# A change to a kernel

A Trainium2 kernel in Tile. Each change is traced through the code before it is run; then its result is given, and at the end why.

## The inputs

From the reference program:

~~~python
kernel_name = 'mk_seq_postln_d1_jaxref_r4_eec7fc'
_drawn_inputs = setup_inputs
def setup_inputs(seed: int=0):
    np.random.seed(seed)
    _w = jnp.asarray
    def _L0_attn_setup():
        import jax, jax.numpy as jnp
        import numpy as np
        B, T, C = (2, 512, 256)
        N_HEAD = 16
        HEAD_DIM = C // N_HEAD
        ATTN_MODE = 'local'
        LOCAL_ATTN_CTX = 64
        def build_mask(n, attn_mode, local_attn_ctx):
            i = jnp.arange(n)[:, None]
            j = jnp.arange(n)[None, :]
            causal = j <= i
            if attn_mode == 'all':
                return causal
            if attn_mode == 'local':
                return causal & (j >= i - local_attn_ctx)
            if attn_mode == 'strided':
                return causal & (j % local_attn_ctx == 0)
            raise ValueError(attn_mode)
        key = jax.random.key(seed)
        k1, k2, k3 = jax.random.split(key, 3)
        s = 0.02
        return {'x': jax.random.normal(k1, (B, T, C), dtype=jnp.float32), 'W_attn': jax.random.normal(k2, (C, 3 * C), dtype=jnp.float32) * s, 'b_attn': jnp.zeros((3 * C,), dtype=jnp.float32), 'W_proj': jax.random.normal(k3, (C, C), dtype=jnp.float32) * s, 'b_proj': jnp.zeros((C,), dtype=jnp.float32)}
    _L0_attn_in = _L0_attn_setup()
    def _L0_ffn_setup():
        import jax, jax.numpy as jnp
        import numpy as np
        LN_EPS = 1e-12
        key = jax.random.key(seed)
        ks = jax.random.split(key, 8)
        B, S, H, I, E = (4, 512, 256, 1024, 8)
        sH = 1.0 / np.sqrt(H)
        sI = 1.0 / np.sqrt(I)
        return {'hidden_states': jax.random.normal(ks[0], (B, S, H), dtype=jnp.float32), 'Wr': jax.random.uniform(ks[1], (E, H), jnp.float32, -sH, sH), 'W1': jax.random.uniform(ks[2], (E, H, I), jnp.float32, -sH, sH), 'b1': jax.random.uniform(ks[3], (E, I), jnp.float32, -sH, sH), 'Wo': jax.random.uniform(ks[4], (I, H), jnp.float32, -sI, sI), 'bo': jax.random.uniform(ks[5], (H,), jnp.float32, -sI, sI), 'gamma': jnp.ones((H,), jnp.float32), 'beta': jnp.zeros((H,), jnp.float32)}
    _L0_ffn_in = _L0_ffn_setup()
    _d = {'L0_attn_x': _L0_attn_in['x'], 'L0_attn_W_attn': _L0_attn_in['W_attn'], 'L0_attn_b_attn': _L0_attn_in['b_attn'], 'L0_attn_W_proj': _L0_attn_in['W_proj'], 'L0_attn_b_proj': _L0_attn_in['b_proj'], 'L0_ffn_Wr': _L0_ffn_in['Wr'], 'L0_ffn_W1': _L0_ffn_in['W1'], 'L0_ffn_b1': _L0_ffn_in['b1'], 'L0_ffn_Wo': _L0_ffn_in['Wo'], 'L0_ffn_bo': _L0_ffn_in['bo'], 'L0_ffn_gamma': _L0_ffn_in['gamma'], 'L0_ffn_beta': _L0_ffn_in['beta']}
    _x0 = _d['L0_attn_x']
    _d['L0_attn_x'] = jax.random.normal(jax.random.fold_in(jax.random.key(seed), 1), (2, 2048, 256), dtype=_x0.dtype)
    del _x0
    return _d
def setup_inputs(seed=0):
    import zlib
    import numpy as np
    out = dict(_drawn_inputs(seed))
    spreads = {'L0_attn_b_attn': (0.0, 0.1),
     'L0_attn_b_proj': (0.0, 0.1),
     'L0_ffn_gamma': (1.0, 0.2),
     'L0_ffn_beta': (0.0, 0.1)}
    factors = {'L0_attn_W_attn': 3.177, 'L0_ffn_b1': 8.0, 'L0_ffn_bo': 5.907}
    for name, (base, spread) in spreads.items():
        noise = np.random.default_rng([zlib.crc32(name.encode()), seed]).standard_normal(out[name].shape)
        drawn = base * np.exp(spread * noise) if base else spread * noise
        out[name] = jnp.asarray(drawn.astype(out[name].dtype))
    for name, factor in factors.items():
        out[name] = (out[name] * factor).astype(out[name].dtype)
    return out
~~~

## The kernel

This version passes the check below.

~~~python
from contextlib import ExitStack
import concourse.bass as bass
import concourse.tile as tile
from concourse import mybir
from concourse.bass import ds, ts
from concourse.masks import make_identity
from concourse._compat import with_exitstack
F32 = mybir.dt.float32
BF16 = mybir.dt.bfloat16
I32 = mybir.dt.int32
AF = mybir.ActivationFunctionType
ALU = mybir.AluOpType
AX = mybir.AxisListType
P = 128
CTX = 64
HD = 16
CH = 512
TPC = CH // P
NEG = -1.0e30
LN_EPS_BLOCK = 1e-5
LN_EPS_FFN = 1e-12
@with_exitstack
def kernel_body(
    ctx: ExitStack,
    tc: tile.TileContext,
    x: bass.AP,
    w_attn: bass.AP,
    b_attn: bass.AP,
    w_proj: bass.AP,
    b_proj: bass.AP,
    wr: bass.AP,
    w1: bass.AP,
    b1: bass.AP,
    wo: bass.AP,
    bo: bass.AP,
    gamma: bass.AP,
    beta: bass.AP,
    out: bass.AP,
):
    nc = tc.nc
    B, T, C = x.shape
    E, _, FF = w1.shape
    KC = C // P
    NH = C // HD
    NT = B * T // P
    TPB = T // P
    NF = FF // P
    NB = (B * T - E) // P + E
    GB = 3
    assert NB % GB == 0 and C == 256 and NH == 16
    xf = x.rearrange("b t c -> (b t) c")
    of = out.rearrange("b t c -> (b t) c")
    const = ctx.enter_context(tc.tile_pool(name="const", bufs=1))
    wpool = ctx.enter_context(tc.tile_pool(name="wpool", bufs=1))
    dram = ctx.enter_context(tc.tile_pool(name="dram", bufs=1, space=bass.MemoryType.DRAM))
    x1_d = dram.tile([B * T, C], F32, name="x1_d")
    ident = const.tile([P, P], F32, name="ident")
    make_identity(nc, ident)
    ident_b = const.tile([P, P], BF16, name="ident_b")
    nc.vector.tensor_copy(ident_b, ident)
    eps_block = const.tile([P, 1], F32, name="eps_block")
    nc.gpsimd.memset(eps_block, LN_EPS_BLOCK)
    eps_ffn = const.tile([P, 1], F32, name="eps_ffn")
    nc.gpsimd.memset(eps_ffn, LN_EPS_FFN)
    minus_half = const.tile([P, 1], F32, name="minus_half")
    nc.gpsimd.memset(minus_half, -0.5)
    logits = const.tile([P, NT, E], F32, name="logits")
    wrT = wpool.tile([P, KC, E], F32, name="wrT")
    def layernorm_scale(pool, mv, n, eps, name):
        sd = pool.tile([P, n], F32, tag="sd", name=f"sd_{name}")
        nc.scalar.activation(sd, mv[:, :, 1], AF.Sqrt, bias=eps, scale=1.0)
        rs = pool.tile([P, n], F32, tag="rs", name=f"rs_{name}")
        nc.vector.reciprocal(rs, sd)
        return rs
    with ExitStack() as att:
        aw = att.enter_context(tc.tile_pool(name="aw", bufs=1))
        xp = att.enter_context(tc.tile_pool(name="xp", bufs=2))
        p2 = att.enter_context(tc.tile_pool(name="p2", bufs=2))
        small = att.enter_context(tc.tile_pool(name="small", bufs=4))
        ps_s = att.enter_context(tc.tile_pool(name="ps_s", bufs=1, space=bass.MemoryType.PSUM))
        ps_t = att.enter_context(tc.tile_pool(name="ps_t", bufs=2, space=bass.MemoryType.PSUM))
        ps_m = att.enter_context(tc.tile_pool(name="ps_m", bufs=2, space=bass.MemoryType.PSUM))
        def psum(name):
            return ps_m.tile([P, 512], F32, tag="pm", name=name)
        def load_x(c):
            xt = xp.tile([P, TPC, C], F32, tag="xt", name=f"xt_{c}")
            nc.sync.dma_start(
                out=xt, in_=xf[ts(c, CH), :].rearrange("(j p) c -> p j c", p=P)
            )
            return xt
        xts = {0: load_x(0)}
        wa = aw.tile([P, KC, 3 * C], F32, name="wa")
        wav = w_attn.rearrange("(k p) f -> p k f", p=P)
        nc.sync.dma_start(out=wa[:, :, 0 : 2 * C], in_=wav[:, :, 0 : 2 * C])
        nc.sync.dma_start(out=wa[:, :, 2 * C : 3 * C], in_=wav[:, :, 2 * C : 3 * C])
        bst = aw.tile([3 * KC, P], F32, name="bst")
        nc.sync.dma_start(out=bst, in_=b_attn.rearrange("(g p) -> g p", p=P))
        wpj = aw.tile([P, KC, C], F32, name="wpj")
        nc.sync.dma_start(out=wpj, in_=w_proj.rearrange("(k p) f -> p k f", p=P))
        bv_bc = aw.tile([P, C], F32, name="bv_bc")
        nc.sync.dma_start(out=bv_bc, in_=b_attn[2 * C : 3 * C].partition_broadcast(P))
        bp_bc = aw.tile([P, C], F32, name="bp_bc")
        nc.sync.dma_start(out=bp_bc, in_=b_proj.partition_broadcast(P))
        wrs = aw.tile([E, C], F32, name="wrs")
        nc.sync.dma_start(out=wrs, in_=wr)
        bqkv = aw.tile([P, 3 * KC], F32, name="bqkv")
        pb = psum("pb")
        nc.tensor.transpose(pb[:, 0 : 3 * KC], bst, ident[0 : 3 * KC, 0 : 3 * KC])
        nc.vector.tensor_copy(bqkv, pb[:, 0 : 3 * KC])
        for k in range(KC):
            pw = psum(f"pw_{k}")
            nc.tensor.transpose(pw[:, 0:E], wrs[:, ts(k, P)], ident[0:E, 0:E])
            nc.vector.tensor_copy(wrT[:, k, :], pw[:, 0:E])
        par_i = aw.tile([P, 1], I32, name="par_i")
        nc.gpsimd.iota(par_i, pattern=[[0, 1]], base=0, channel_multiplier=1)
        nc.vector.tensor_scalar(par_i, par_i, HD, None, ALU.bitwise_and)
        par_f = aw.tile([P, 1], F32, name="par_f")
        nc.vector.tensor_copy(par_f, par_i)
        half = aw.tile([P, 2], F32, name="half")
        unit = HD**-0.5 / HD
        nc.vector.tensor_scalar(half[:, 0:1], par_f, -unit, HD**-0.5, ALU.mult, ALU.add)
        nc.vector.tensor_scalar(half[:, 1:2], par_f, unit, None, ALU.mult)
        bq1 = aw.tile([P, KC], F32, name="bq1")
        nc.vector.tensor_scalar(bq1, bqkv[:, 0:KC], half[:, 1:2], None, ALU.mult)
        low, high = slice(0, CTX), slice(CTX, P)
        row63 = aw.tile([P, 2], F32, name="row63")
        row_i = aw.tile([P, 1], I32, name="row_i")
        off_i = aw.tile([P, P], I32, name="off_i")
        lag_i = aw.tile([P, 2, CTX], I32, name="lag_i")
        for part in (low, high):
            nc.gpsimd.iota(row_i[part], pattern=[[0, 1]], base=0, channel_multiplier=1)
            nc.gpsimd.iota(off_i[part], pattern=[[1, P]], base=0, channel_multiplier=-1)
            nc.gpsimd.iota(lag_i[part], pattern=[[0, 2], [1, CTX]], base=0, channel_multiplier=-1)
        nc.vector.tensor_copy(row63[:, 0:1], row_i)
        nc.vector.tensor_scalar(row63[:, 0:1], row63[:, 0:1], CTX - 1.0, None, ALU.is_equal)
        nc.vector.tensor_scalar(row63[:, 1:2], row63[:, 0:1], -1.0, 1.0, ALU.mult, ALU.add)
        off = aw.tile([P, P], F32, name="off")
        nc.vector.tensor_copy(off, off_i)
        lag = aw.tile([P, P], F32, name="lag")
        nc.vector.tensor_copy(lag, lag_i.rearrange("p a q -> p (a q)"))
        nc.vector.tensor_scalar(lag, lag, 0.0, row63[:, 0:1], ALU.is_gt, ALU.max)
        m_a = aw.tile([P, P], BF16, name="m_a")
        nc.vector.tensor_scalar(m_a, lag, NEG, None, ALU.mult)
        one = aw.tile([P, P], F32, name="one")
        nc.vector.tensor_scalar(one, off, 0.0, row63[:, 1:2], ALU.is_equal, ALU.mult)
        two = aw.tile([P, P], F32, name="two")
        nc.vector.tensor_scalar(two, off, CTX + 1.0, None, ALU.is_equal)
        nc.vector.tensor_tensor(one, one, two, ALU.subtract)
        nc.vector.tensor_scalar(two, off, 1.5, row63[:, 0:1], ALU.is_gt, ALU.mult)
        nc.vector.tensor_tensor(one, one, two, ALU.add)
        m_b = aw.tile([P, 4, P], BF16, name="m_b")
        nc.vector.tensor_copy(m_b, one.unsqueeze(1).to_broadcast([P, 4, P]))
        m_b = m_b.rearrange("p h c -> p (h c)")
        late = aw.tile([P, P], F32, name="late")
        nc.vector.tensor_scalar(late, off, float(CTX), NEG, ALU.is_gt, ALU.mult)
        nc.vector.tensor_scalar(off, off, 0.0, NEG, ALU.is_lt, ALU.mult)
        nc.vector.tensor_tensor(off, off, late, ALU.add)
        nc.vector.memset(off[low, 0:CTX], NEG)
        m_first = aw.tile([P, 4, P], BF16, name="m_first")
        nc.vector.tensor_copy(m_first, off.unsqueeze(1).to_broadcast([P, 4, P]))
        m_first = m_first.rearrange("p h c -> p (h c)")
        qs, ks, vs, vh, xbs, xTs, x1s, x1Ts, pxs = {}, {}, {}, {}, {}, {}, {}, {}, {}
        banks, probs, maxes, sums, pTs, pas, rTs, avs = {}, {}, {}, {}, {}, {}, {}, {}
        def project(c, piece, part):
            pm = psum(f"pj_{c}_{piece}_{part}")
            if piece == 0:
                for j in range(TPC):
                    nc.tensor.transpose(pm[:, ts(j, P)], xts[c][:, j, ts(part, P)], ident)
            elif piece in (1, 2):
                f = (piece - 1) * KC + part
                for k in range(KC):
                    nc.tensor.matmul(
                        pm, lhsT=wa[:, k, ts(f, P)], rhs=xTs[c][:, k, :],
                        start=(k == 0), stop=(k == KC - 1),
                    )
            else:
                for a in range(2):
                    for k in range(KC):
                        nc.tensor.matmul(
                            pm[:, ts(a, C)],
                            lhsT=xTs[c][:, k, ts(2 * part + a, P)],
                            rhs=wa[:, k, 2 * C : 3 * C],
                            start=(k == 0), stop=(k == KC - 1),
                        )
            pxs[c, piece, part] = pm
        def prepare(c, piece):
            first = c % (TPB // TPC) == 0
            if piece == 0:
                if c + 1 < B * T // CH:
                    xts[c + 1] = load_x(c + 1)
                xTs[c] = p2.tile([P, KC, CH], F32, tag="xT", name=f"xT_{c}")
                xbs[c] = xp.tile([P, TPC, C], F32, tag="xb", name=f"xb_{c}")
            elif piece == 1:
                qs[c] = p2.tile([P, KC, 2, CH], F32, tag="q", name=f"q_{c}")
            elif piece == 2:
                ks[c] = p2.tile([P, KC, CTX + CH], F32, tag="k", name=f"k_{c}")
                if first:
                    nc.gpsimd.memset(ks[c][:, :, 0:CTX], 0.0)
                else:
                    nc.gpsimd.tensor_copy(ks[c][:, :, 0:CTX], ks[c - 1][:, :, CH : CH + CTX])
            else:
                vs[c] = p2.tile([P, TPC, NH // 2, 3, HD], F32, tag="v", name=f"v_{c}")
                nc.gpsimd.memset(vs[c][:, :, :, 1, :].rearrange("p j m d -> p (j m) d"), 0.0)
                vh[c] = p2.tile([P, TPC, NH // 2, 3, HD], F32, tag="h", name=f"h_{c}")
                if first:
                    nc.gpsimd.memset(vh[c][0:CTX, 0].rearrange("p m s d -> p (m s d)"), 0.0)
        def keep(c, piece, part):
            pm = pxs.pop((c, piece, part))
            if piece == 0:
                if part == 0:
                    nc.vector.tensor_copy(xTs[c][:, part, :], pm)
                else:
                    nc.scalar.copy(xTs[c][:, part, :], pm)
            elif piece == 1:
                nc.scalar.activation(
                    qs[c][:, part, 1, :], pm, AF.Identity,
                    bias=bq1[:, part : part + 1], scale=half[:, 1:2],
                )
                nc.vector.tensor_scalar(
                    qs[c][:, part, 0, :], pm, bqkv[:, part : part + 1], half[:, 0:1],
                    ALU.add, ALU.mult,
                )
            elif piece == 2:
                f = KC + part
                if part == 0:
                    nc.vector.tensor_scalar(
                        ks[c][:, part, CTX : CTX + CH], pm, bqkv[:, f : f + 1], None, ALU.add
                    )
                else:
                    nc.scalar.activation(
                        ks[c][:, part, CTX : CTX + CH], pm, AF.Identity,
                        bias=bqkv[:, f : f + 1], scale=1.0,
                    )
            else:
                for a in range(2):
                    nc.vector.tensor_tensor(
                        vs[c][:, 2 * part + a, :, 0::2, :],
                        pm[:, ts(a, C)].rearrange("p (m s d) -> p m s d", s=2, d=HD),
                        bv_bc.rearrange("p (m s d) -> p m s d", s=2, d=HD),
                        ALU.add,
                    )
                if part == 1:
                    v, h = vs[c], vh[c]
                    row = "p j m s d -> p j (m s d)"
                    if c % (TPB // TPC) > 0:
                        nc.sync.dma_start(
                            out=h[low, 0].rearrange("p m s d -> p (m s d)"),
                            in_=vs[c - 1][high, TPC - 1].rearrange("p m s d -> p (m s d)"),
                        )
                    nc.sync.dma_start(
                        out=h[low, 1:TPC].rearrange(row), in_=v[high, 0 : TPC - 1].rearrange(row)
                    )
                    nc.sync.dma_start(out=h[high].rearrange(row), in_=v[low].rearrange(row))
        def scores(i, pair):
            c, j = divmod(i, TPC)
            if pair == 0:
                banks[i] = {}
            for r in (2 * pair, 2 * pair + 1):
                sc = ps_s.tile([P, 4, P], F32, tag=f"s{r}", name=f"s_{i}_{r}")
                banks[i][r] = sc
                rows = (low, high)[r % 2]
                nc.tensor.matmul(
                    sc.rearrange("p h c -> p (h c)"),
                    lhsT=ident_b if i % TPB == 0 else m_a[rows],
                    rhs=m_first if i % TPB == 0 else m_b[rows],
                    start=True, stop=False,
                )
            for g in range(KC):
                for o in range(2):
                    for a in range(2):
                        for r in (2 * pair, 2 * pair + 1):
                            rows = slice(32 * r, 32 * r + 32)
                            t0 = j * P + a * CTX
                            nc.tensor.matmul(
                                banks[i][r][a * CTX : (a + 1) * CTX, 2 * g + o, :],
                                lhsT=qs[c][rows, g, o, t0 : t0 + CTX],
                                rhs=ks[c][rows, g, t0 : t0 + P],
                                start=False,
                                stop=(g == KC - 1 and o == 1),
                            )
        def row_max(i, r):
            if r == 0:
                probs[i] = p2.tile([P, 4, 4, P], F32, tag="pr", name=f"pr_{i}", bufs=3)
                maxes[i] = small.tile([P, 4, 4], F32, tag="nm", name=f"nm_{i}")
            nc.vector.tensor_reduce(maxes[i][:, r, :], banks[i][r], AX.X, ALU.max, negate=True)
        def exps(i, r):
            for x in range(4):
                nc.scalar.activation(
                    probs[i][:, r, x, :], banks[i][r][:, x, :], AF.Exp,
                    bias=maxes[i][:, r, x : x + 1], scale=1.0,
                )
        def fold(i, pair):
            pr = probs[i]
            if pair == 0:
                sums[i] = p2.tile([P, NH, P // 2], F32, tag="fd", name=f"fd_{i}")
            fd = sums[i]
            two = slice(2 * pair, 2 * pair + 2)
            nc.gpsimd.tensor_tensor(
                fd[:, 8 * pair : 8 * pair + 8, :],
                pr[:, two, :, 0:CTX].rearrange("p r x c -> p (r x) c"),
                pr[:, two, :, CTX:P].rearrange("p r x c -> p (r x) c"), ALU.add,
            )
            if pair == 1:
                n = P // 4
                while n >= 8:
                    nc.gpsimd.tensor_tensor(
                        fd[:, :, 0:n], fd[:, :, 0:n], fd[:, :, n : 2 * n], ALU.add
                    )
                    n //= 2
        def inverse(i):
            sm = small.tile([P, NH], F32, tag="sm", name=f"sm_{i}")
            nc.vector.tensor_reduce(sm, sums.pop(i)[:, :, 0:8], AX.X, ALU.add)
            ri = small.tile([P, NH], F32, tag="ri", name=f"ri_{i}")
            nc.vector.reciprocal(ri, sm)
            rw = p2.tile([P, KC, 4, 2, HD], F32, tag="rw", name=f"rw_{i}")
            nc.gpsimd.tensor_copy(
                rw.rearrange("p g r o d -> p r g o d"),
                ri.rearrange("p (r g o) -> p r g o", r=4, g=KC).unsqueeze(4).to_broadcast(
                    [P, 4, KC, 2, HD]
                ),
            )
            rTs[i] = rw
        def turn(i, r):
            if r == 0:
                pTs[i] = p2.tile([P, 4, 4, P], F32, tag="pT", name=f"pT_{i}")
            pt = ps_t.tile([P, 4, P], F32, tag="pt", name=f"pt_{i}_{r}")
            for x in range(4):
                nc.tensor.transpose(pt[:, x, :], probs[i][:, r, x, :], ident)
            if r == 0:
                nc.scalar.copy(pTs[i][:, r], pt)
            else:
                nc.vector.tensor_copy(pTs[i][:, r], pt)
        def weigh(i):
            c, j = divmod(i, TPC)
            pT = pTs.pop(i)
            pa = psum(f"pa_{i}")
            values = [t[c][:, j].rearrange("p m s d -> p m (s d)") for t in (vh, vs)]
            for g in range(KC):
                for a in range(2):
                    for o in range(2):
                        for r in range(4):
                            nc.tensor.matmul(
                                pa[32 * r : 32 * r + 32, g * P + a * CTX : g * P + (a + 1) * CTX],
                                lhsT=values[a][:, 4 * g + r, o * HD : o * HD + 32],
                                rhs=pT[:, r, 2 * g + o, a * CTX : (a + 1) * CTX],
                                start=(o == 0), stop=(o == 1),
                            )
            pas[i] = pa
        def turn_inverse(i):
            pt = ps_t.tile([P, 4, P], F32, tag="pt", name=f"pr1_{i}")
            rw = rTs.pop(i).rearrange("p g r o d -> p g (r o d)")
            for g in range(KC):
                nc.tensor.transpose(pt[:, g, :], rw[:, g, :], ident)
            rT = p2.tile([P, KC * P], F32, tag="rT", name=f"rT_{i}")
            nc.scalar.copy(rT, pt[:, 0:KC, :].rearrange("p g t -> p (g t)"))
            rTs[i] = rT
        def normalise(i):
            av = p2.tile([P, KC * P], F32, tag="av", name=f"av_{i}")
            nc.vector.tensor_tensor(av, pas.pop(i)[:, 0:C], rTs.pop(i), ALU.mult)
            avs[i] = av
        def join(i):
            c, j = divmod(i, TPC)
            av = avs.pop(i)
            py = psum(f"py_{i}")
            for k in range(KC):
                nc.tensor.matmul(
                    py[:, 0:C], lhsT=av[:, ts(k, P)], rhs=wpj[:, k, :],
                    start=(k == 0), stop=(k == KC - 1),
                )
            s = xbs[c][:, j, :]
            nc.vector.tensor_tensor(s, py[:, 0:C], s, ALU.add)
            st = small.tile([P, 6], F32, tag="st", name=f"st_{i}")
            mv = small.tile([P, 2], F32, tag="mv", name=f"mv_{i}")
            nc.vector.bn_stats(st, s)
            nc.vector.bn_aggr(mv, st)
            maxes[i] = mv
        def norm(i):
            c, j = divmod(i, TPC)
            mv = maxes.pop(i)
            rs = small.tile([P, 1], F32, tag="rs", name=f"rs_{i}")
            nc.gpsimd.tensor_tensor(rs, mv[:, 1:2], eps_block, ALU.add)
            nc.gpsimd.tensor_tensor(rs, rs, minus_half, ALU.pow)
            x1 = xp.tile([P, C], F32, tag="x1", name=f"x1_{i}", bufs=4)
            nc.gpsimd.tensor_scalar(
                x1, xbs[c][:, j, :], mv[:, 0:1], rs, ALU.subtract, ALU.mult
            )
            nc.sync.dma_start(out=x1_d[ts(i, P), :], in_=x1)
            x1s[i] = x1
        def turn_x1(i):
            c, j = divmod(i, TPC)
            if j == 0:
                x1Ts[c] = p2.tile([P, TPC, KC, P], F32, tag="x1T", name=f"x1T_{c}")
            pt = ps_t.tile([P, 4, P], F32, tag="pt", name=f"px1_{i}")
            x1 = x1s.pop(i)
            for k in range(KC):
                nc.tensor.transpose(pt[:, k, :], x1[:, ts(k, P)], ident)
            nc.scalar.copy(x1Ts[c][:, j], pt[:, 0:KC, :])
        def route(c):
            pl = psum(f"pl_{c}")
            for j in range(TPC):
                for k in range(KC):
                    nc.tensor.matmul(
                        pl[:, j * E : (j + 1) * E], lhsT=x1Ts[c][:, j, k, :], rhs=wrT[:, k, :],
                        start=(k == 0), stop=(k == KC - 1),
                    )
            nc.vector.tensor_copy(
                logits[:, c * TPC : (c + 1) * TPC, :].rearrange("p j e -> p (j e)"),
                pl[:, 0 : TPC * E],
            )
        ET = mybir.EngineType
        att.enter_context(
            tc.manual_schedule(engines={ET.PE, ET.DVE, ET.Activation, ET.Pool, ET.SP})
        )
        def add_bias(c):
            nc.gpsimd.tensor_tensor(
                xbs[c], xts[c], bp_bc.unsqueeze(1).to_broadcast([P, TPC, C]), ALU.add
            )
        for n in range(4):
            prepare(0, n)
            for part in range(2):
                project(0, n, part)
                keep(0, n, part)
        add_bias(0)
        for i in range(NT + 4):
            t = i if i < NT else None
            u = i - 1 if 0 <= i - 1 < NT else None
            c, piece = i // TPC + 1, i % TPC
            more = c < NT // TPC
            if more:
                prepare(c, piece)
            if u is not None:
                turn(u, 0)
                turn(u, 1)
            if t is not None:
                scores(t, 0)
                row_max(t, 0)
                exps(t, 0)
                row_max(t, 1)
                scores(t, 1)
            if u is not None:
                fold(u, 1)
                turn(u, 2)
                turn(u, 3)
            if t is not None:
                exps(t, 1)
                row_max(t, 2)
                row_max(t, 3)
            if more:
                project(c, piece, 0)
                keep(c, piece, 0)
            if t is not None:
                exps(t, 2)
            if u is not None:
                inverse(u)
                weigh(u)
                turn_inverse(u)
            if 0 <= i - 3 < NT:
                turn_x1(i - 3)
            if more:
                project(c, piece, 1)
            if u is not None:
                normalise(u)
            if t is not None:
                exps(t, 3)
            if more:
                keep(c, piece, 1)
            if u is not None:
                join(u)
            if 0 <= i - 2 < NT:
                norm(i - 2)
            if t is not None:
                fold(t, 0)
            if more and piece == 1:
                add_bias(c)
            if i >= 3 and (i - 3) % TPC == TPC - 1:
                route((i - 3) // TPC)
    ps_sc = ctx.enter_context(tc.tile_pool(name="ps_sc", bufs=2, space=bass.MemoryType.PSUM))
    ps_1 = ctx.enter_context(tc.tile_pool(name="ps_1", bufs=4, space=bass.MemoryType.PSUM))
    def psum(name):
        return ps_1.tile([P, 512], F32, tag="ps", name=name)
    def psum2(name):
        return ps_sc.tile([P, 2, 512], F32, tag="sc", name=name)
    fw = ctx.enter_context(tc.tile_pool(name="fw", bufs=1))
    b1_rows = fw.tile([E * NF, P], F32, name="b1_rows")
    nc.sync.dma_start(out=b1_rows, in_=b1.rearrange("e (f p) -> (e f) p", p=P))
    b1T = fw.tile([P, E, NF], F32, name="b1T")
    p_b1 = psum("p_b1")
    nc.tensor.transpose(p_b1[:, 0 : E * NF], b1_rows, ident[0 : E * NF, 0 : E * NF])
    nc.vector.tensor_copy(b1T.rearrange("p e f -> p (e f)"), p_b1[:, 0 : E * NF])
    wo_sb = fw.tile([P, NF, C], F32, name="wo_sb")
    nc.sync.dma_start(out=wo_sb, in_=wo.rearrange("(k p) f -> p k f", p=P))
    bo_bc = fw.tile([P, C], F32, name="bo_bc")
    nc.sync.dma_start(out=bo_bc, in_=bo.partition_broadcast(P))
    ga_bc = fw.tile([P, C], F32, name="ga_bc")
    nc.sync.dma_start(out=ga_bc, in_=gamma.partition_broadcast(P))
    be_bc = fw.tile([P, C], F32, name="be_bc")
    nc.sync.dma_start(out=be_bc, in_=beta.partition_broadcast(P))
    g_idx = fw.tile([P, NB], I32, name="g_idx")
    s_idx = fw.tile([P, NB], I32, name="s_idx")
    eid = fw.tile([P, NB], I32, name="eid")
    with tc.tile_pool(name="rt", bufs=1) as rt, tc.tile_pool(name="rt2", bufs=3) as rt2:
        def iota(shape, pattern, base, cm, name):
            ti = rt.tile(shape, I32, name=f"{name}_i")
            nc.gpsimd.iota(ti, pattern=pattern, base=base, channel_multiplier=cm)
            tf = rt.tile(shape, F32, name=f"{name}_f")
            nc.vector.tensor_copy(tf, ti)
            return tf
        e_rank = iota([P, E], [[-1, E]], E, 0, "e_rank")
        col = iota([P, P], [[1, P]], 0, 0, "col")
        tile128 = iota([P, NT], [[P, NT]], 0, 0, "tile128")
        tok1 = iota([P, NT], [[P, NT]], 1, 1, "tok1")
        before = rt.tile([P, P], BF16, name="before")
        nc.gpsimd.memset(before, 1.0)
        nc.gpsimd.affine_select(
            out=before, in_=before, pattern=[[1, P]], compare_op=ALU.is_gt,
            fill=0.0, base=0, channel_multiplier=-1,
        )
        ones = rt.tile([P, P], BF16, name="ones")
        nc.gpsimd.memset(ones, 1.0)
        go_on = rt.tile([P, E, NT], F32, name="go_on")
        nc.gpsimd.memset(go_on, 1.0)
        nc.gpsimd.memset(go_on[:, :, 0:1], 0.0)
        one_e = rt.tile([P, E], F32, name="one_e")
        nc.gpsimd.memset(one_e, 1.0)
        top = rt.tile([P, NT], F32, name="top")
        nc.vector.tensor_reduce(top, logits, AX.X, ALU.max)
        eq = rt.tile([P, NT, E], F32, name="eq")
        nc.vector.tensor_tensor(
            eq, logits, top.unsqueeze(2).to_broadcast([P, NT, E]), ALU.is_equal
        )
        nc.vector.tensor_tensor(
            eq, eq, e_rank.unsqueeze(1).to_broadcast([P, NT, E]), ALU.mult
        )
        nc.vector.tensor_reduce(top, eq, AX.X, ALU.max)
        oh = rt.tile([P, NT, E], BF16, name="oh")
        nc.vector.tensor_tensor(
            oh, eq, top.unsqueeze(2).to_broadcast([P, NT, E]), ALU.is_equal
        )
        ohf = oh.rearrange("p t e -> p (t e)")
        p_rank = psum("p_rank")
        nc.tensor.matmul(p_rank[:, 0 : NT * E], lhsT=before, rhs=ohf, start=True, stop=True)
        p_cnt = psum("p_cnt")
        nc.tensor.matmul(p_cnt[:, 0 : NT * E], lhsT=ones, rhs=ohf, start=True, stop=True)
        cnt = rt.tile([P, E, NT], F32, name="cnt")
        nc.vector.tensor_copy(cnt, p_cnt[:, 0 : NT * E].rearrange("p (t e) -> p e t", e=E))
        upto = rt.tile([P, E, NT], F32, name="upto")
        nc.vector.tensor_tensor_scan(
            upto.rearrange("p e t -> p (e t)"),
            go_on.rearrange("p e t -> p (e t)"),
            cnt.rearrange("p e t -> p (e t)"),
            0.0, ALU.mult, ALU.add,
        )
        more = rt.tile([P, E, NT], F32, name="more")
        nc.vector.tensor_tensor(
            more,
            upto[:, :, NT - 1 : NT].to_broadcast([P, E, NT]),
            tile128.unsqueeze(1).to_broadcast([P, E, NT]),
            ALU.is_gt,
        )
        nblk = rt.tile([P, E], F32, name="nblk")
        nc.vector.tensor_reduce(nblk, more, AX.X, ALU.add)
        bend = rt.tile([P, E], F32, name="bend")
        nc.vector.tensor_tensor_scan(bend, one_e, nblk, 0.0, ALU.mult, ALU.add)
        base = rt.tile([P, E], F32, name="base")
        nc.vector.tensor_tensor(base, bend, nblk, ALU.subtract)
        nc.vector.tensor_scalar(base, base, float(P), None, ALU.mult)
        nc.vector.tensor_tensor(upto, upto, cnt, ALU.subtract)
        nc.vector.tensor_tensor(
            upto, upto, base.unsqueeze(2).to_broadcast([P, E, NT]), ALU.add
        )
        place = rt.tile([P, NT, E], F32, name="place")
        nc.vector.tensor_tensor(
            place,
            p_rank[:, 0 : NT * E].rearrange("p (t e) -> p t e", e=E),
            upto.rearrange("p e t -> p t e"),
            ALU.add,
        )
        nc.vector.tensor_tensor(place, place, oh, ALU.mult)
        pos = rt.tile([P, NT], F32, name="pos")
        nc.vector.tensor_reduce(pos, place, AX.X, ALU.add)
        pos_i = rt.tile([P, NT], I32, name="pos_i")
        nc.vector.tensor_copy(pos_i, pos)
        lo_i = rt.tile([P, NT], I32, name="lo_i")
        nc.vector.tensor_scalar(lo_i, pos_i, P - 1, None, ALU.bitwise_and)
        hi_i = rt.tile([P, NT], I32, name="hi_i")
        nc.vector.tensor_scalar(hi_i, pos_i, 7, None, ALU.logical_shift_right)
        lo = rt.tile([P, NT], F32, name="lo")
        nc.vector.tensor_copy(lo, lo_i)
        hi = rt.tile([P, NT], F32, name="hi")
        nc.vector.tensor_copy(hi, hi_i)
        done = rt.tile([P, NB, E], F32, name="done")
        nc.vector.tensor_tensor(
            done,
            bend.unsqueeze(1).to_broadcast([P, NB, E]),
            col[:, 0:NB].unsqueeze(2).to_broadcast([P, NB, E]),
            ALU.is_le,
        )
        eidf = rt.tile([P, NB], F32, name="eidf")
        nc.vector.tensor_reduce(eidf, done, AX.X, ALU.add)
        nc.vector.tensor_scalar(eidf, eidf, float(E - 1), None, ALU.min)
        nc.vector.tensor_copy(eid, eidf)
        p_tok = psum("p_tok")
        for t in range(NT):
            row = rt2.tile([P, P], F32, tag="row", name=f"row_{t}")
            nc.vector.tensor_scalar(row, col, lo[:, t : t + 1], None, ALU.is_equal)
            blk = rt2.tile([P, NB], F32, tag="blk", name=f"blk_{t}")
            nc.vector.tensor_scalar(
                blk, col[:, 0:NB], hi[:, t : t + 1], tok1[:, t : t + 1],
                ALU.is_equal, ALU.mult,
            )
            nc.tensor.matmul(
                p_tok[:, 0:NB], lhsT=row, rhs=blk, start=(t == 0), stop=(t == NT - 1)
            )
        tokf = rt.tile([P, NB], F32, name="tokf")
        nc.vector.tensor_scalar(tokf, p_tok[:, 0:NB], -1.0, None, ALU.add)
        away = rt.tile([P, NB], F32, name="away")
        nc.vector.tensor_scalar(away, tokf, 0.0, float(2 * B * T), ALU.is_lt, ALU.mult)
        nc.vector.tensor_tensor(away, away, tokf, ALU.add)
        nc.vector.tensor_copy(s_idx, away)
        nc.vector.tensor_scalar(tokf, tokf, 0.0, None, ALU.max)
        nc.vector.tensor_copy(g_idx, tokf)
    f2 = ctx.enter_context(tc.tile_pool(name="f2", bufs=2))
    f3 = ctx.enter_context(tc.tile_pool(name="f3", bufs=3))
    f6 = ctx.enter_context(tc.tile_pool(name="f6", bufs=6))
    fs = ctx.enter_context(tc.tile_pool(name="fs", bufs=4))
    xgs, wbs, bcs, xTs, gTs, pys = {}, {}, {}, {}, {}, {}
    xbos, xbes = {}, {}
    def gather(b):
        xg = f6.tile([P, C], F32, tag="xg", name=f"xg_{b}")
        nc.gpsimd.indirect_dma_start(
            out=xg,
            out_offset=None,
            in_=x1_d[:, :],
            in_offset=bass.IndirectOffsetOnAxis(ap=g_idx[:, b : b + 1], axis=0),
        )
        xgs[b] = xg
    def load_weights(b):
        e_sp = nc.sync.value_load(eid[0:1, b : b + 1], min_val=0, max_val=E - 1)
        wb = f3.tile([P, KC, FF], F32, tag="wb", name=f"wb_{b}")
        nc.sync.dma_start(
            out=wb, in_=w1[ds(e_sp, 1), :, :].rearrange("e (k p) f -> p (e k) f", p=P)
        )
        wbs[b] = wb
    def load_bias(b):
        e_dve = nc.vector.value_load(eid[0:1, b : b + 1], min_val=0, max_val=E - 1)
        bc = fs.tile([P, NF], F32, tag="bc", name=f"bc_{b}")
        nc.vector.tensor_copy(bc, b1T[:, ds(e_dve, 1), :].rearrange("p e f -> p (e f)"))
        bcs[b] = bc
    def residuals(b):
        xbos[b] = fs.tile([P, C], F32, tag="xbo", name=f"xbo_{b}")
        nc.gpsimd.tensor_tensor(xbos[b], xgs[b], bo_bc, ALU.add)
        xbes[b] = fs.tile([P, C], F32, tag="xbe", name=f"xbe_{b}")
        nc.gpsimd.tensor_tensor(xbes[b], xgs[b], be_bc, ALU.add)
    def turn_in(b):
        px = psum(f"pg_{b}")
        for k in range(KC):
            nc.tensor.transpose(px[:, ts(k, P)], xgs[b][:, ts(k, P)], ident)
        xT = f3.tile([P, KC, P], F32, tag="xgT", name=f"xgT_{b}")
        xTs[b] = px, xT
    def keep_turned(b):
        px, xT = xTs[b]
        nc.vector.tensor_copy(xT.rearrange("p k t -> p (k t)"), px[:, 0:C])
    def first_layer(b, h):
        if h == 0:
            gTs[b] = psum2(f"ph_{b}"), f2.tile([P, NF, P], F32, tag="gT", name=f"gT_{b}")
        ph, _ = gTs[b]
        wb, xT = wbs[b], xTs[b][1]
        for f in range(h * NF // 2, (h + 1) * NF // 2):
            for k in range(KC):
                nc.tensor.matmul(
                    ph[:, h, ts(f % (NF // 2), P)],
                    lhsT=wb[:, k, ts(f, P)], rhs=xT[:, k, :],
                    start=(k == 0), stop=(k == KC - 1),
                )
    def gelus(b, h):
        ph, gT = gTs[b]
        for f in range(h * NF // 2, (h + 1) * NF // 2):
            nc.scalar.activation(
                gT[:, f, :], ph[:, h, ts(f % (NF // 2), P)], AF.Gelu,
                bias=bcs[b][:, f : f + 1], scale=1.0,
            )
    def second_layer(b):
        gT = gTs.pop(b)[1]
        py = psum(f"py2_{b}")
        for f in range(NF):
            nc.tensor.matmul(
                py[:, 0:C], lhsT=gT[:, f, :], rhs=wo_sb[:, f, :],
                start=(f == 0), stop=(f == NF - 1),
            )
        pys[b] = py
    def stats(v, eps, name):
        st = fs.tile([P, 6], F32, tag=f"st{name[0]}", name=f"st_{name}")
        mv = fs.tile([P, 2], F32, tag=f"mv{name[0]}", name=f"mv_{name}")
        nc.vector.bn_stats(st, v)
        nc.vector.bn_aggr(mv, st)
        rs = fs.tile([P, 1], F32, tag=f"rs{name[0]}", name=f"rs_{name}")
        nc.gpsimd.tensor_tensor(rs, mv[:, 1:2], eps, ALU.add)
        nc.gpsimd.tensor_tensor(rs, rs, minus_half, ALU.pow)
        return mv, rs
    def finish_block(b):
        y = f3.tile([P, C], F32, tag="y", name=f"y_{b}")
        nc.vector.tensor_tensor(y, pys.pop(b)[:, 0:C], xbos.pop(b), ALU.add)
        mv, rs = stats(y, eps_ffn, f"b{b}")
        yield
        nc.vector.scalar_tensor_tensor(y, y, mv[:, 0:1], ga_bc, ALU.subtract, ALU.mult)
        nc.vector.scalar_tensor_tensor(y, y, rs, xbes.pop(b), ALU.mult, ALU.add)
        yield
        mv, rs = stats(y, eps_block, f"c{b}")
        yield
        res = f3.tile([P, C], F32, tag="res", name=f"res_{b}")
        nc.vector.tensor_scalar(res, y, mv[:, 0:1], rs, ALU.subtract, ALU.mult)
        nc.gpsimd.indirect_dma_start(
            out=of[:, :],
            out_offset=bass.IndirectOffsetOnAxis(ap=s_idx[:, b : b + 1], axis=0),
            in_=res,
            in_offset=None,
            bounds_check=B * T - 1,
            oob_is_err=False,
        )
        yield
    ET = mybir.EngineType
    with tc.manual_schedule(engines={ET.PE, ET.DVE, ET.Activation, ET.Pool}):
        for b in range(3):
            load_weights(b)
            load_bias(b)
        for b in range(4):
            gather(b)
        for b in range(2):
            turn_in(b)
            keep_turned(b)
        residuals(0)
        for h in range(2):
            first_layer(0, h)
            gelus(0, h)
        for b in range(NB + 1):
            last = finish_block(b - 1) if b > 0 else iter(())
            if b + 4 < NB:
                gather(b + 4)
            next(last, None)
            if b + 1 < NB:
                first_layer(b + 1, 0)
                gelus(b + 1, 0)
                residuals(b + 1)
            next(last, None)
            if b + 3 < NB:
                load_weights(b + 3)
                load_bias(b + 3)
            next(last, None)
            if b + 1 < NB:
                first_layer(b + 1, 1)
                gelus(b + 1, 1)
            if b + 2 < NB:
                turn_in(b + 2)
                keep_turned(b + 2)
            next(last, None)
            if b < NB:
                second_layer(b)
_INS = [
    "L0_attn_x", "L0_attn_W_attn", "L0_attn_b_attn", "L0_attn_W_proj", "L0_attn_b_proj",
    "L0_ffn_Wr", "L0_ffn_W1", "L0_ffn_b1", "L0_ffn_Wo", "L0_ffn_bo", "L0_ffn_gamma", "L0_ffn_beta",
]
_OUTS = [((2, 2048, 256), "float32")]
def kernel(**inputs):
    import numpy as _np
    import concourse.bacc as _bacc
    import concourse.tile as _tile
    from concourse import mybir as _mybir
    from concourse.bass_utils import run_bass_kernel_spmd as _run
    nc = _bacc.Bacc("TRN2", target_bir_lowering=False, num_devices=1)
    arrays, args = {}, []
    for name in _INS:
        a = _np.ascontiguousarray(inputs[name])
        arrays[f"in_{name}_dram"] = a
        args.append(nc.dram_tensor(f"in_{name}_dram", a.shape, _mybir.dt.from_np(a.dtype), kind="ExternalInput").ap())
    for i, (shape, dtype) in enumerate(_OUTS):
        dt = _mybir.dt.from_np(_np.dtype(dtype))
        args.append(nc.dram_tensor(f"out_{i}_dram", shape, dt, kind="ExternalOutput").ap())
    with _tile.TileContext(nc) as tc:
        kernel_body(tc, *args)
    r = _run(nc, [arrays], core_ids=[0])
    got = tuple(r.results[0][f"out_{i}_dram"] for i in range(len(_OUTS)))
    return got[0]
~~~

## The check

Each version is built for the chip and then run in the instruction-level simulator with its race detector on. The run must end, and the outputs must be finite and agree with the reference within bounds. A version can fail by a data race, a semaphore race, a deadlock, NaN or inf, wrong values, a read of memory that it has not written, or a refusal by the build. The simulator fills memory that was never written with NaN and refuses most reads of bytes that still belong to an earlier tile. Tile gives a tile its slot at its first write; tiles of one tag take their slots in the order in which the code first writes them, while other ready work may be reordered; a deadlock over slots is found when the kernel is built.

## Change 1, to the kernel above

~~~diff
--- before.py
+++ after.py
@@ -160,7 +160,7 @@
         nc.vector.tensor_copy(m_first, off.unsqueeze(1).to_broadcast([P, 4, P]))
         m_first = m_first.rearrange("p h c -> p (h c)")
         qs, ks, vs, vh, xbs, xTs, x1s, x1Ts, pxs = {}, {}, {}, {}, {}, {}, {}, {}, {}
-        banks, probs, maxes, sums, pTs, pas, rTs, avs = {}, {}, {}, {}, {}, {}, {}, {}
+        pts, banks, probs, maxes, sums, pTs, pas, rTs, avs, norms = [{} for _ in range(10)]
         def project(c, piece, part):
             pm = psum(f"pj_{c}_{piece}_{part}")
             if piece == 0:
@@ -251,11 +251,10 @@
                         out=h[low, 1:TPC].rearrange(row), in_=v[high, 0 : TPC - 1].rearrange(row)
                     )
                     nc.sync.dma_start(out=h[high].rearrange(row), in_=v[low].rearrange(row))
-        def scores(i, pair):
+        def scores(i):
             c, j = divmod(i, TPC)
-            if pair == 0:
-                banks[i] = {}
-            for r in (2 * pair, 2 * pair + 1):
+            banks[i] = {}
+            for r in range(4):
                 sc = ps_s.tile([P, 4, P], F32, tag=f"s{r}", name=f"s_{i}_{r}")
                 banks[i][r] = sc
                 rows = (low, high)[r % 2]
@@ -267,9 +266,9 @@
                 )
             for g in range(KC):
                 for o in range(2):
-                    for a in range(2):
-                        for r in (2 * pair, 2 * pair + 1):
-                            rows = slice(32 * r, 32 * r + 32)
+                    for r in range(4):
+                        rows = slice(32 * r, 32 * r + 32)
+                        for a in range(2):
                             t0 = j * P + a * CTX
                             nc.tensor.matmul(
                                 banks[i][r][a * CTX : (a + 1) * CTX, 2 * g + o, :],
@@ -326,7 +325,10 @@
             pt = ps_t.tile([P, 4, P], F32, tag="pt", name=f"pt_{i}_{r}")
             for x in range(4):
                 nc.tensor.transpose(pt[:, x, :], probs[i][:, r, x, :], ident)
-            if r == 0:
+            pts[i, r] = pt
+        def keep_turned(i, r):
+            pt = pts.pop((i, r))
+            if r % 2 == 0:
                 nc.scalar.copy(pTs[i][:, r], pt)
             else:
                 nc.vector.tensor_copy(pTs[i][:, r], pt)
@@ -346,25 +348,25 @@
                                 start=(o == 0), stop=(o == 1),
                             )
             pas[i] = pa
+        def keep_weighed(i):
+            av = p2.tile([P, KC, P], F32, tag="av", name=f"av_{i}", bufs=3)
+            nc.scalar.copy(av.rearrange("p g t -> p (g t)"), pas.pop(i)[:, 0:C])
+            avs[i] = av
         def turn_inverse(i):
             pt = ps_t.tile([P, 4, P], F32, tag="pt", name=f"pr1_{i}")
             rw = rTs.pop(i).rearrange("p g r o d -> p g (r o d)")
             for g in range(KC):
                 nc.tensor.transpose(pt[:, g, :], rw[:, g, :], ident)
-            rT = p2.tile([P, KC * P], F32, tag="rT", name=f"rT_{i}")
-            nc.scalar.copy(rT, pt[:, 0:KC, :].rearrange("p g t -> p (g t)"))
-            rTs[i] = rT
+            rTs[i] = pt
         def normalise(i):
-            av = p2.tile([P, KC * P], F32, tag="av", name=f"av_{i}")
-            nc.vector.tensor_tensor(av, pas.pop(i)[:, 0:C], rTs.pop(i), ALU.mult)
-            avs[i] = av
+            nc.vector.tensor_tensor(avs[i], avs[i], rTs.pop(i)[:, 0:KC, :], ALU.mult)
         def join(i):
             c, j = divmod(i, TPC)
             av = avs.pop(i)
             py = psum(f"py_{i}")
             for k in range(KC):
                 nc.tensor.matmul(
-                    py[:, 0:C], lhsT=av[:, ts(k, P)], rhs=wpj[:, k, :],
+                    py[:, 0:C], lhsT=av[:, k, :], rhs=wpj[:, k, :],
                     start=(k == 0), stop=(k == KC - 1),
                 )
             s = xbs[c][:, j, :]
@@ -373,15 +375,18 @@
             mv = small.tile([P, 2], F32, tag="mv", name=f"mv_{i}")
             nc.vector.bn_stats(st, s)
             nc.vector.bn_aggr(mv, st)
-            maxes[i] = mv
-        def norm(i):
-            c, j = divmod(i, TPC)
-            mv = maxes.pop(i)
+            norms[i] = mv
+        def norm_scale(i):
+            mv = norms[i]
             rs = small.tile([P, 1], F32, tag="rs", name=f"rs_{i}")
             nc.gpsimd.tensor_tensor(rs, mv[:, 1:2], eps_block, ALU.add)
             nc.gpsimd.tensor_tensor(rs, rs, minus_half, ALU.pow)
+            norms[i] = mv, rs
+        def norm(i):
+            c, j = divmod(i, TPC)
+            mv, rs = norms.pop(i)
             x1 = xp.tile([P, C], F32, tag="x1", name=f"x1_{i}", bufs=4)
-            nc.gpsimd.tensor_scalar(
+            nc.vector.tensor_scalar(
                 x1, xbs[c][:, j, :], mv[:, 0:1], rs, ALU.subtract, ALU.mult
             )
             nc.sync.dma_start(out=x1_d[ts(i, P), :], in_=x1)
@@ -394,7 +399,10 @@
             x1 = x1s.pop(i)
             for k in range(KC):
                 nc.tensor.transpose(pt[:, k, :], x1[:, ts(k, P)], ident)
-            nc.scalar.copy(x1Ts[c][:, j], pt[:, 0:KC, :])
+            pts[i] = pt
+        def keep_x1(i):
+            c, j = divmod(i, TPC)
+            nc.scalar.copy(x1Ts[c][:, j], pts.pop(i)[:, 0:KC, :])
         def route(c):
             pl = psum(f"pl_{c}")
             for j in range(TPC):
@@ -422,64 +430,72 @@
                 keep(0, n, part)
         add_bias(0)
         for i in range(NT + 4):
-            t = i if i < NT else None
-            u = i - 1 if 0 <= i - 1 < NT else None
+            t, u, w, z = (n if 0 <= n < NT else None for n in range(i, i - 4, -1))
             c, piece = i // TPC + 1, i % TPC
             more = c < NT // TPC
             if more:
                 prepare(c, piece)
+            if w is not None:
+                inverse(w)
+            if t is not None:
+                scores(t)
+                row_max(t, 0)
             if u is not None:
                 turn(u, 0)
+                keep_turned(u, 0)
                 turn(u, 1)
             if t is not None:
-                scores(t, 0)
-                row_max(t, 0)
                 exps(t, 0)
                 row_max(t, 1)
-                scores(t, 1)
             if u is not None:
-                fold(u, 1)
-                turn(u, 2)
-                turn(u, 3)
+                keep_turned(u, 1)
+            if z is not None:
+                norm_scale(z)
+            if more:
+                project(c, piece, 0)
             if t is not None:
                 exps(t, 1)
                 row_max(t, 2)
                 row_max(t, 3)
+                fold(t, 0)
+            if u is not None:
+                turn(u, 2)
+                keep_turned(u, 2)
+                turn(u, 3)
+                keep_turned(u, 3)
             if more:
-                project(c, piece, 0)
                 keep(c, piece, 0)
+            if z is not None:
+                norm(z)
             if t is not None:
                 exps(t, 2)
-            if u is not None:
-                inverse(u)
-                weigh(u)
-                turn_inverse(u)
-            if 0 <= i - 3 < NT:
-                turn_x1(i - 3)
             if more:
                 project(c, piece, 1)
+            if w is not None:
+                turn_inverse(w)
+                normalise(w)
             if u is not None:
-                normalise(u)
+                weigh(u)
             if t is not None:
                 exps(t, 3)
+                fold(t, 1)
             if more:
                 keep(c, piece, 1)
             if u is not None:
-                join(u)
-            if 0 <= i - 2 < NT:
-                norm(i - 2)
-            if t is not None:
-                fold(t, 0)
+                keep_weighed(u)
+            if z is not None:
+                turn_x1(z)
+                keep_x1(z)
+            if w is not None:
+                join(w)
             if more and piece == 1:
                 add_bias(c)
-            if i >= 3 and (i - 3) % TPC == TPC - 1:
-                route((i - 3) // TPC)
-    ps_sc = ctx.enter_context(tc.tile_pool(name="ps_sc", bufs=2, space=bass.MemoryType.PSUM))
+            if z is not None and z % TPC == TPC - 1:
+                route(z // TPC)
+    ps_h = ctx.enter_context(tc.tile_pool(name="ps_h", bufs=4, space=bass.MemoryType.PSUM))
     ps_1 = ctx.enter_context(tc.tile_pool(name="ps_1", bufs=4, space=bass.MemoryType.PSUM))
     def psum(name):
         return ps_1.tile([P, 512], F32, tag="ps", name=name)
-    def psum2(name):
-        return ps_sc.tile([P, 2, 512], F32, tag="sc", name=name)
     fw = ctx.enter_context(tc.tile_pool(name="fw", bufs=1))
     b1_rows = fw.tile([E * NF, P], F32, name="b1_rows")
     nc.sync.dma_start(out=b1_rows, in_=b1.rearrange("e (f p) -> (e f) p", p=P))
@@ -623,7 +639,7 @@
     f3 = ctx.enter_context(tc.tile_pool(name="f3", bufs=3))
     f6 = ctx.enter_context(tc.tile_pool(name="f6", bufs=6))
     fs = ctx.enter_context(tc.tile_pool(name="fs", bufs=4))
-    xgs, wbs, bcs, xTs, gTs, pys = {}, {}, {}, {}, {}, {}
+    xgs, wbs, bcs, xTs, gTs, phs, pys = {}, {}, {}, {}, {}, {}, {}
     xbos, xbes = {}, {}
     def gather(b):
         xg = f6.tile([P, C], F32, tag="xg", name=f"xg_{b}")
@@ -662,25 +678,26 @@
         nc.vector.tensor_copy(xT.rearrange("p k t -> p (k t)"), px[:, 0:C])
     def first_layer(b, h):
         if h == 0:
-            gTs[b] = psum2(f"ph_{b}"), f2.tile([P, NF, P], F32, tag="gT", name=f"gT_{b}")
-        ph, _ = gTs[b]
+            gTs[b] = f2.tile([P, NF, P], F32, tag="gT", name=f"gT_{b}")
+        ph = ps_h.tile([P, NF // 2, P], F32, tag="ph", name=f"ph_{b}_{h}")
+        phs[b, h] = ph
         wb, xT = wbs[b], xTs[b][1]
         for f in range(h * NF // 2, (h + 1) * NF // 2):
             for k in range(KC):
                 nc.tensor.matmul(
-                    ph[:, h, ts(f % (NF // 2), P)],
+                    ph[:, f % (NF // 2), :],
                     lhsT=wb[:, k, ts(f, P)], rhs=xT[:, k, :],
                     start=(k == 0), stop=(k == KC - 1),
                 )
     def gelus(b, h):
-        ph, gT = gTs[b]
+        ph, gT = phs.pop((b, h)), gTs[b]
         for f in range(h * NF // 2, (h + 1) * NF // 2):
             nc.scalar.activation(
-                gT[:, f, :], ph[:, h, ts(f % (NF // 2), P)], AF.Gelu,
+                gT[:, f, :], ph[:, f % (NF // 2), :], AF.Gelu,
                 bias=bcs[b][:, f : f + 1], scale=1.0,
             )
     def second_layer(b):
-        gT = gTs.pop(b)[1]
+        gT = gTs.pop(b)
         py = psum(f"py2_{b}")
         for f in range(NF):
             nc.tensor.matmul(
~~~

### Trace

1. Hunks in diff order.
   - Dict line: ten names, adding `pts` and `norms`.
   - `scores(i)`: all four `s0`..`s3` banks in one call, with loop order r then a.
   - `turn` / `keep_turned`: the `pt` evacuation is split off; even r goes to ScalarE, odd r to VectorE.
   - `keep_weighed`, `turn_inverse`, `normalise`, `join`: `av` becomes [P, KC, P] with bufs=3; tag `rT` is gone; the inverse stays in PSUM tag `pt`.
   - `norm_scale` / `norm`: the scale stays on Pool, the x1 arithmetic moves to VectorE.
   - `turn_x1` / `keep_x1`: split.
   - Main loop: stages t=i, u=i-1, w=i-2, z=i-3.
   - FFN: `ps_h` (tag `ph`, 4 bufs) replaces `ps_sc` (2 bufs of two banks); `phs` is added.

2. Names. Ten targets meet `range(10)`. `maxes` now holds only row maxima, so `norms[i]` no longer shares keys with it. `norm_scale` reads `norms[i]` as mv, stores `(mv, rs)`, and `norm` pops the pair. The generator `range(i, i - 4, -1)` yields i, i-1, i-2, i-3. The last z is 31, at i=34, inside `range(NT + 4)`=0..35. The FFN's later `keep_turned` is bound after the attention loop has been traced, so each caller finds the right function.

3. `scores`. Each bank gets its mask matmul with start=True over the whole bank, then 8 accumulating matmuls (g, o, a), none with start. Within a bank the (g, o) order is kept, and `stop` does not change data by the Trainium skill's PSUM page. Row tile r writes only bank `s{r}`, so two row tiles never share a bank. Banks for tile t wait for `exps(t-1, 3)`, which stands in the preceding iteration. Does any reader of the old bank stand later? No: `row_max` and `exps` are both in that iteration. Closed.

4. Tag `pt`, two slots, one iteration: turn u0 takes A, u1 takes B, u2 takes A, u3 takes B, the inverse of w takes A, x1 of z takes B. The readers are `keep_turned(u,0)` before u2, `keep_turned(u,1)` before u3, `keep_turned(u,2)` before `turn_inverse(w)`, and `keep_turned(u,3)` before `turn_x1(z)`. `normalise(w)` and `keep_x1(z)` follow their writers at once. Every release is written before the reuse.

5. Tag `pm`, two slots: project part 0 takes A, part 1 takes B, `pa` takes A, `py` takes B, `pl` takes A. `keep(...,0)` precedes project part 1. `keep(...,1)` and `keep_weighed(u)` both precede `join(w)`. `route` follows `keep_weighed`. No cycle. `pa` no longer waits for the inverse, since ScalarE empties it into `av`.

6. Operands. `normalise` is a VectorE product of SBUF `avs[i]` with PSUM `[:, 0:KC, :]`: one PSUM input, both [128, 2, 128]. `avs[i]` is written by `keep_weighed(i)` at iteration i+1 and read at i+2. `av` has at most two live tiles against bufs=3. `norm` on VectorE takes two [P,1] fp32 scalars, one dtype, as the Trainium skill's Vector page requires. Legal.

7. `fd`, two slots. `fold(t,0)` writes fd_i at iteration i; `inverse(w)` reads fd_(i-2) at the head of iteration i, before that write. Live at the write: fd_(i-1) plus the new one. Two fit. Pair 0 is folded after `exps(t,1)`, pair 1 after `exps(t,3)`. `pr` has three slots for tiles i and i-1. `rw` is written and turned in one iteration.

8. `xb`: does the later `norm` lengthen its life? `xbs[c] = xp.tile([P, TPC, C], F32, tag="xb", ...)` is in `xp`, bufs=2, and the diff leaves that alone. The first write of each is `add_bias(c)`, called at `more and piece == 1`, where c = i//4 + 1. So xb_0 is written in the prologue, xb_1 at i=1, xb_2 at i=5. With two slots, xb_2 needs the slot of xb_0.

9. Readers of xb_0: `join(0..3)` and `norm(0..3)`. In the old loop `norm(i - 2)` read tile 3 at i=5, and `norm` stood above `add_bias` in that iteration, so the slot was released just in time. In the new loop `join(3)` has w=3 at i=5, still above `add_bias(2)`. But `norm(z)` has z=3 at i=6, one iteration after `add_bias(2)`, and it still reads `xbs[c][:, j, :]` with c=0, j=3.

10. Could VectorE run `norm(3)` ahead while Pool waits? `norm(3)` takes `rs` from `norm_scale(3)`, which is two `nc.gpsimd.tensor_tensor` instructions at i=6. Pool is in `manual_schedule(engines={... ET.Pool ...})`, so Pool keeps written order: `add_bias(2)` at i=5 stands before `norm_scale(3)` at i=6. Hence `add_bias(2)` waits for the release of xb_0, the release waits for `norm(3)`, `norm(3)` waits for `norm_scale(3)`, and that is queued behind `add_bias(2)`. The cycle is closed inside one engine's order.

11. Could another write to xb_2 come first or another slot be free? xb_1 holds tiles 4..7, whose `join(4)` comes only at i=6, so it is live. `prepare(2,0)` at i=4 only calls `tile()` and writes nothing. No third slot exists. VectorE order gives the same dependence independently: `norm(3)` is at i=6 in its queue, and the joins there feed it. The cycle stands.

12. Remaining places. `x1` (4 bufs) is written by `norm(z)` and read by `turn_x1(z)` in the same iteration. `x1T` is finished by `keep_x1` before `route`. `ph`: four one-bank slots plus four `ps_1` banks make 8 banks; `gelus(b,h)` follows each `first_layer(b,h)`, so slots turn over. Values there are unchanged.

13. Weighing. Numerics, PSUM slots and operands trace clean. The one fault is the `xb` tag, held one iteration too long for two slots, first met at `add_bias(2)`, i=5. It does not depend on timing, since both Pool instructions have a fixed order. The slot wait can never be satisfied, so the forecast is a deadlock over slots, found when the kernel is built.

Verdict before the run: it deadlocks (chance of passing: 3 in 100).

### Result

The version deadlocked.

~~~text
DeadlockException: Deadlock detected!
Tile xb_2_791 (needed by I-1127, InstTensorTensor from kernel.py::423) is waiting for a slot of tag 'xb' of pool 'xp' (bufs=2); all of that tag's slots are held by xb_0_176, xb_1_234.
If the tiles on a line above must be live at the same time, raise bufs= for their tag or give some of them another tag.
  line 795, in kernel: with _tile.TileContext(nc) as tc:
~~~

## Trying a fix

Steps 8 to 11 found this fault. The message's `xb_2_791` is the tile that `add_bias(2)` first writes at i=5, and `xb_0_176` and `xb_1_234` fill bufs=2. The repair must place that write below `norm(3)`, at i=6, without another buffer.

~~~diff
--- before.py
+++ after.py
@@ -489,5 +489,5 @@
             if w is not None:
                 join(w)
-            if more and piece == 1:
+            if more and piece == 2:
                 add_bias(c)
             if z is not None and z % TPC == TPC - 1:
~~~

`add_bias(c)` now stands at i=4c-2, below the `norm` of the last tile of chunk c-2 in that same iteration, so each xb slot is released by earlier code. Its first `join` comes at i=4c+2. `xts[c]` lives one iteration longer, yet `load_x(c+2)` comes only at i=4c, so two slots suffice. No space is added. The other tags trace without a cycle; a race or a value fault hidden behind the deadlock remains the risk. Chance of passing: 89 in 100.

The patched version passed the check.

The run confirms that with `add_bias(c)` at piece 2 the kernel builds and its outputs agree; it was not run on a chip. The patch cures the fault, and gives up one iteration of lead for the residual. The try's "The repair must place that write below `norm(3)`" is too strong: a third `xb` slot would also break the wait, its space untested.

## Why change 1 failed

The deciding rule: an engine under `tc.manual_schedule` keeps written order, so a tile's first write on it cannot wait for a reader whose input the same engine makes further down. Tile gives the slot at that first write.

In the passing kernel `norm(i - 2)` reached the last tile of a chunk in the iteration of `add_bias(c)` and stood above it, which made piece 1 and bufs=2 safe.

On a chip. The build stops while the instructions are being ordered, so no program exists and nothing reaches a chip.

The trace in hindsight. The forecast of the trace was right. Steps 8 to 10 decided it.

Step 11 is false in "VectorE order gives the same dependence independently" and "the joins there feed it". The join at i=6 is `join(4)`; `norm(3)` is fed by `join(3)` at i=5. No VectorE instruction before `norm(3)` needs xb_2, whose first join is `join(8)` at i=10, so VectorE order alone closes no cycle; the Pool order does. Step 11 is also wrong that `prepare(2,0)` "only calls `tile()` and writes nothing": it also loads xt_3 through `load_x(3)`, but it writes nothing to xb_2, so the conclusion holds.

Step 3 is false in "two row tiles never share a bank". The mask matmul reads `m_a[rows]` with `rows = (low, high)[r % 2]`, so in bank `s1` it uses partitions 64..127 against 32..63 for the scores, and in `s2` 0..63 against 64..95. The passing kernel has the same mask matmuls, so this does not bear on the deadlock.

The first result settles which tag blocks and that both of its slots are held. The Pool link was read from the code, and the patched version's pass agrees with it. No second fault showed.

To carry over. When a software-pipelined loop moves the last reader of a tile to a later iteration, recount the tag's slots at the next tile's first write, and check whether that reader, or anything it depends on, is queued behind the write on an engine whose order is fixed by `manual_schedule`.
